# A change to a kernel

A Trainium2 kernel in raw Bass for eight cores. Each change is traced through the code before it is run; then its result is given, and at the end why.

## The inputs

From the reference program:

~~~python
kernel_name = 'mk_conv_seq_d1_conv_nchw256_4ce75c'
_drawn_inputs = setup_inputs
def setup_inputs(seed: int = 0):
    np.random.seed(seed)
    _w = jnp.asarray
    def _rec_inputs():
        import jax
        import jax.numpy as jnp
        _gk = jax.random.key(seed)
        x = -0.0002928 + 1 * jax.random.normal(jax.random.fold_in(_gk, 1), (4, 256, 64, 64), jnp.float32)
        return x
    x = _rec_inputs()
    def _L0_conv_setup():
        import jax, jax.numpy as jnp
        import numpy as np
        EPS = 1e-05
        key = jax.random.key(seed)
        ks = jax.random.split(key, 6)
        B, C, H, W = (4, 256, 64, 64)
        Cr = C // 4
        return {'x': jax.random.normal(ks[0], (B, C, H, W), dtype=jnp.float32), 'gamma': jax.random.normal(ks[1], (1,), dtype=jnp.float32), 'w1': jax.random.normal(ks[2], (Cr, C), dtype=jnp.float32) * 0.05, 'b1': jax.random.normal(ks[3], (Cr,), dtype=jnp.float32) * 0.05, 'w2': jax.random.normal(ks[4], (C, Cr), dtype=jnp.float32) * 0.05, 'b2': jax.random.normal(ks[5], (C,), dtype=jnp.float32) * 0.05}
    _L0_conv_all = _L0_conv_setup()
    _L0_conv_in = {k: v for k, v in _L0_conv_all.items() if k in ('gamma', 'w1', 'b1', 'w2', 'b2', )}
    del _L0_conv_all
    return {
        "x": x,
        "L0_conv_gamma": _L0_conv_in["gamma"],
        "L0_conv_w1": _L0_conv_in["w1"],
        "L0_conv_b1": _L0_conv_in["b1"],
        "L0_conv_w2": _L0_conv_in["w2"],
        "L0_conv_b2": _L0_conv_in["b2"],
    }
def setup_inputs(seed=0):
    import zlib
    import numpy as np
    out = dict(_drawn_inputs(seed))
    spreads = {}
    factors = {'L0_conv_w1': 3.122}
    for name, (base, spread) in spreads.items():
        noise = np.random.default_rng([zlib.crc32(name.encode()), seed]).standard_normal(out[name].shape)
        drawn = base * np.exp(spread * noise) if base else spread * noise
        out[name] = jnp.asarray(drawn.astype(out[name].dtype))
    for name, factor in factors.items():
        out[name] = (out[name] * factor).astype(out[name].dtype)
    return out
~~~

## The kernel

This version passes the check below. Parts that the changes do not touch are left out, as marked.

~~~python
import math
from collections import namedtuple
from contextlib import ExitStack
import numpy as np
import concourse.bass as bass
from concourse import mybir
F32 = mybir.dt.float32
F16 = mybir.dt.float16
I32 = mybir.dt.int32
ALU = mybir.AluOpType
ACT = mybir.ActivationFunctionType
AX = mybir.AxisListType
CORES = 8
P = 128
BLK = 512
TPB = BLK // P
RING = 4
EXPONENTS = 2
LAG = 4
E_SLOTS = 6
Z_COPIES = 2
EPS = 1e-5
XS = 6
ES = 13
ZS = ES + 12
VAR_SAFE = 1e-3
Tile = namedtuple("Tile", "k kind row blk t v acc first last o kept taken pair bank before")
GROUP = 2
PAIR_TILES = 2
def block_order(NB):
    QB = NB // 2
    columns = [b for i in range(QB) for b in (i, QB + i)]
    return [columns[1], columns[0]] + columns[2:]
def tile_order(NB, NT, CH, slots):
    QB, QT = NB // 2, NT // 2
# ... lines 36 to 40 left out
    own0 = None
    def add(kind, row, blk, t, pv=False, first=False, last=False, kept=(), taken=(), pair=None):
        nonlocal v, o
        other = kind == "other"
        k = len(tiles)
        bank = k % RING if own0 is None else (k - own0) % (RING - 1)
        tiles.append(Tile(k, kind, row, blk, t, v if pv else None, len(accs) if pv else None, first, last,
                          o if other else None, kept, taken, pair, bank, holds.get(bank)))
        holds[bank] = tiles[-1]
        v += pv
        o += other
    def turn(b):
        for k in range(CH):
            add("turn", b, None, k)
# ... lines 55 to 95 left out
def attention_gate_kernel(nc, xt, xq, gamma, w1t, b1, w2t, b2, out):
    NB, _, _, C = xt.shape
    N = NB * BLK
    NT = N // P
    QB, QT = NB // 2, NT // 2
    NQ = N // 2
    R = w1t.shape[1]
    CH = C // P
    assert CH == 2 and NB == 8 and GROUP == 2
    KEEP_SLOTS = 32
    KEEP_COLS = PAIR_TILES * P
# ... lines 107 to 109 left out
    TILES = len(tiles)
    by_v = [tile for tile in tiles if tile.v is not None]
    turns = [tile for tile in tiles if tile.kind == "turn"]
    others = [tile for tile in tiles if tile.o is not None]
    ends = {tile.k: tile for tile in by_v if tile.last}
    keeping = {tile.k: n for n, tile in enumerate(tile for tile in tiles if tile.kept)}
    OTHERS = len(others)
    PER_GROUP = GROUP * NB
    GROUPS = OTHERS // PER_GROUP
    OWN0 = TILES - QB * TPB
    OWN_ACC0 = len(accs) - QB
    PAIR0 = others[-1].k + 1
    PAIRS = (OWN0 - PAIR0) // (2 * TPB)
    TURNED = 2 * CH
    EXP_SLOTS = PER_GROUP + 2
    W_LAG = PER_GROUP + 1
    z_copy, z_prior, newest = {}, {}, {}
    for tile in by_v:
        z_copy[tile.v] = tile.t % Z_COPIES
        z_prior[tile.v] = newest.get((tile.blk, z_copy[tile.v]))
        newest[tile.blk, z_copy[tile.v]] = tile.v
    def column(row):
        return place[row // TPB] * TPB + row % TPB
    with ExitStack() as ctx:
        def sb(name, shape, dt):
            return ctx.enter_context(nc.sbuf_tensor(name, shape, dt))
        def sem(name):
            return ctx.enter_context(nc.semaphore(name))
        xh = sb("xh", [P, CH, N], F16)
        xl = sb("xl", [P, CH, N], F16)
        xTh = sb("xTh", [P, NT, C], F16)
        xTl = sb("xTl", [P, NT, C], F16)
        store = sb("store", [P, EXP_SLOTS, BLK], F32)
        x_in = store[:, 0:NB * TPB * C // BLK, :].rearrange("p s n -> p (s n)").rearrange("p (i t c) -> p i t c", i=NB, t=TPB)
# ... lines 144 to 148 left out
        zsum = sb("zsum", [P, Z_COPIES, NQ], F32)
        shift = sb("shift", [P, NQ], F16)
        TURN_SLOTS = 3
        keep = sb("keep", [P, KEEP_SLOTS, KEEP_COLS], F32)
        xTn = keep[:, 0:TURN_SLOTS * TPB * C // KEEP_COLS, :].rearrange("p s n -> p (s n)").rearrange(
            "p (u t c) -> p u t c", u=TURN_SLOTS, t=TPB)
        s_mem = keep[:, 0:2 * TPB * BLK // KEEP_COLS, :].rearrange("p s n -> p (s n)").rearrange(
            "p (u t n) -> p u t n", u=2, t=TPB)
        t_ring = sb("t_ring", [P, EXPONENTS, BLK], F32)
        e_ring = sb("e_ring", [P, E_SLOTS, BLK], F32)
        eh_ring = sb("eh_ring", [P, RING, BLK], F16)
        el_ring = sb("el_ring", [P, RING, BLK], F16)
        s_wide = eh_ring[:].rearrange("p i (t j) -> p i t j", t=TPB)
        searched = e_ring[:, 0:TPB * C // BLK, :].rearrange("p s n -> p (s n)").rearrange("p (t c) -> p t c", t=TPB)
        identf = sb("identf", [P, P], F32)
        identh = sb("identh", [P, P], F16)
        ones = sb("ones", [P, 1], F32)
        ones16 = sb("ones16", [P, 1], F16)
        zones = sb("zones", [P, 1], F32)
        stats = sb("stats", [P, NT, 6], F32)
        mv = sb("mv", [P, NT, 2], F32)
        ve = sb("ve", [P, NT], F32)
        half = sb("half", [P, NT], F32)
        r0 = sb("r0", [P, NT], F32)
        r1 = sb("r1", [P, NT], F32)
        r2 = sb("r2", [P, NT], F32)
        r3 = sb("r3", [P, NT], F32)
        rs = sb("rs", [P, NT], F32)
# ... lines 177 to 188 left out
        rz = sb("rz", [P, TPB], F32)
        rz_pair = sb("rz_pair", [P, 2, TPB], F16)
# ... lines 191 to 210 left out
        ps = ctx.enter_context(nc.psum_tensor("ps", [P, 8, BLK], F32))
        ACC = RING
        SIDE = RING - 1
        SUM_BANK, MIN_BANK = 7, 6
        W_COL, H_COL, Z_COL = TPB, TPB + NT, TPB + NT + 1
        def side_bank(i):
            return SIDE if i < QB - 1 else 1
        def acc_bank(n):
            return ACC + CH * (n % 2)
# ... lines 220 to 222 left out
        consts = sem("consts")
# ... lines 224 to 254 left out
        row_exp = sem("row_exp")
        sub_done = sem("sub_done")
        copy_done = sem("copy_done")
        eh_done = sem("eh_done")
        e_done = sem("e_done")
        el_done = sem("el_done")
        z_zero = sem("z_zero")
        z_added = [sem(f"z_added{s}") for s in range(E_SLOTS)]
        pv_done = sem("pv_done")
        acc_done = sem("acc_done")
        zrow_done = sem("zrow_done")
        rzrow_done = sem("rzrow_done")
        w_done = sem("w_done")
        zs_done = sem("zs_done")
        rz_done = sem("rz_done")
        zb_done = sem("zb_done")
        cn_done = sem("cn_done")
        rchain = sem("rchain")
        wh_cast = sem("wh_cast")
        wl_cast = sem("wl_cast")
        wcol_ps = sem("wcol_ps")
        wh_done = sem("wh_done")
        wp_done = sem("wp_done")
# ... lines 278 to 290 left out
        def normalised(i):
            return (norm_act, i + 1) if i < 2 else (norm_done, i - 1)
        def added(v):
            return z_added[v % E_SLOTS], 16 * (v // E_SLOTS + 1)
        def wait_apart(eng, *waits):
            for s, value in waits:
                eng.wait_ge(s, value)
            eng.sem_inc(passed, 1)
        def copies_by(tile):
            if tile.pair is not None:
                return len(keeping) + tile.pair * TPB + tile.t + 1
            return len(keeping) + PAIRS * TPB + tile.blk * (TPB - 1) + min(tile.t + 1, TPB - 1)
        def cols(blk):
            return slice(blk * BLK, (blk + 1) * BLK)
        @block.sync
        def _(sp):
            for i, b in enumerate(prepared):
                sp.dma_start(x_in[:, i], xt[b]).then_inc(x_ld[i], 16)
            sp.dma_start(w1T[:], w1t.rearrange("(k p) r -> p k r", p=P)).then_inc(par_in, 16)
            sp.dma_start(w2T[:], w2t).then_inc(par_in, 16)
            sp.dma_start(b1c[:], b1.rearrange("(r a) -> r a", a=1)).then_inc(par_in, 16)
            with nc.allow_non_contiguous_dma(reason="a few hundred bytes"):
                sp.dma_start(b2c[:], b2.rearrange("(k p) -> p k", p=P)).then_inc(par_in, 16)
            sp.dma_start(gam[:], gamma.rearrange("(a g) -> a g", a=1).broadcast_to([P, 1])).then_inc(par_in, 16)
            wait_apart(sp, (w_done, OTHERS))
            for j in range(QB):
                sp.dma_start(y[:, j], xq[j]).then_inc(y_ld[j], 16)
            for j in [*range(QB - 2), QB - 1, QB - 2]:
                if j == QB - 1:
                    wait_apart(sp, (y_pool, CH))
                    sp.dma_start(out[j], y[:, j]).then_inc(y_out, 16)
                    continue
                for k in range(CH):
                    wait_apart(sp, (y_done, j * CH + k + 1))
                    sp.dma_start(out[j][:, k], y[:, j, k]).then_inc(y_out, 16)
            sp.wait_ge(y_out, 16 * (CH * (QB - 1) + 1))
        @block.gpsimd
        def _(pool):
            nc.gpsimd.memset(identf[:], 0.0).then_inc(consts, 1)
            nc.gpsimd.memset(half[:], -0.5).then_inc(consts, 1)
            nc.gpsimd.memset(ones[:], 1.0).then_inc(consts, 1)
            nc.gpsimd.memset(ones16[:], 1.0).then_inc(consts, 1)
            nc.gpsimd.memset(zones[:], float(2.0 ** -ZS)).then_inc(consts, 1)
            pool.wait_ge(consts, 5)
            nc.gpsimd.affine_select(out=identf[:], in_=identf[:], compare_op=ALU.not_equal, fill=1.0, base=0,
                                    pattern=[[-1, P]], channel_multiplier=1).then_inc(consts, 1)
            def power(n):
                pool.wait_ge(ve_done, n + 1)
                s = slice(2 * n * TPB, 2 * (n + 1) * TPB)
                nc.gpsimd.tensor_tensor(r0[:, s], ve[:, s], half[:, s], ALU.pow).then_inc(pow_done, 1)
            def low_transposed(i):
                wait_apart(pool, (xTh_done, i + 1))
                n = prepared[i] * TPB
                nc.gpsimd.tensor_tensor(xTl[:, n:n + TPB, :], xTn[:, i % TURN_SLOTS], xTh[:, n:n + TPB, :], ALU.subtract
                                        ).then_inc(xTl_done, 1)
            def add_sums(tile):
                v = tile.v
                prior = (z_zero, 1) if z_prior[v] is None else added(z_prior[v])
                wait_apart(pool, (e_done, v + 1), prior)
                nc.gpsimd.dma_start(zsum[:, z_copy[v], cols(tile.blk)], e_ring[:, v % E_SLOTS, :], accum_op=ALU.add
                                    ).then_inc(z_added[v % E_SLOTS], 16)
            nc.gpsimd.memset(zsum[:], 0.0).then_inc(z_zero, 1)
            power(0)
            power(1)
            low_transposed(0)
            power(2)
            power(3)
            low_transposed(1)
            for tile in tiles[TURNED:]:
                if tile.kind == "turn" and tile.t == CH - 1:
                    low_transposed(place[tile.row])
                if tile.v is not None:
                    add_sums(tile)
            wait_apart(pool, (y_ld[QB - 1], 16))
            for k in range(CH):
                wait_apart(pool, (gated, k + 1))
                nc.gpsimd.tensor_tensor(y[:, QB - 1, k, :], y[:, QB - 1, k, :], weight[:, cols(k)], ALU.add
                                        ).then_inc(y_pool, 1)
        @block.scalar
        def _(act):
            act.wait_ge(consts, 6)
            nc.scalar.copy(identh[:], identf[:]).then_inc(par_done, 1)
            def normalise(i):
                act.wait_ge(rs_done, 1)
                for t in range(TPB):
                    n = i * TPB + t
                    last = nc.scalar.activation(xTn[:, i, t, :], x_in[:, i, t, :], ACT.Identity, bias=offset[:, n:n + 1],
                                                scale=rs[:, n:n + 1])
                last.then_inc(norm_act, 1)
            def high_transposed(i):
                act.wait_ge(*normalised(i))
                n = prepared[i] * TPB
                nc.scalar.copy(xTh[:, n:n + TPB, :], xTn[:, i % TURN_SLOTS]).then_inc(xTh_done, 1)
            def high(tile):
                act.wait_ge(s_ready, tile.k + 1)
                nc.scalar.copy(xh[:, tile.t, cols(tile.row)], ps[:, tile.bank, :]).then_inc(xh_done, 1)
            def shifts(i):
                act.wait_ge(turned_ps, i + 1)
                nc.scalar.copy(shift[:, cols(i)], ps[:, ACC + i, :]).then_inc(shift_done, 1)
            for i in range(2):
                normalise(i)
# ... lines 392 to 395 left out
            high_transposed(2)
            act.wait_ge(par_in, 16 * 5)
            nc.scalar.mul(nb2[:], b2c[:], -1.0).then_inc(par_done, 1)
            act.wait_ge(xs_ps, 1)
            nc.scalar.copy(x_row[:], ps[0:1, SUM_BANK, :].rearrange("p (t c) -> p t c", t=CH)).then_inc(xrow_done, 1)
            act.wait_ge(shifts_final, 1)
            for i in range(QB):
                shifts(i)
            def keep_rows(tile):
                if tile.o == PER_GROUP:
                    act.wait_ge(xTl_done, NB)
                if not tile.kept:
                    return
                act.wait_ge(s_ready, tile.k + 1)
                pair, slot = tile.kept[0]
                n = len(tile.kept)
                a = (pair * PAIR_TILES % TPB) * P
                step = tile.kept[1][1] - slot if n > 1 else 1
                to = keep[:, slot:slot + step * (n - 1) + 1:step, :]
                frm = ps[:, tile.bank, a:a + n * KEEP_COLS].rearrange("p (s n) -> p s n", s=n)
                nc.scalar.copy(to, frm).then_inc(copy_done, 1)
            def row_exps(tile):
                g = tile.o // PER_GROUP
                act.wait_ge(s_ready, tile.k + 1)
                if tile.v is not None:
                    act.wait_ge(sub_done, tile.v + 1)
                if tile.o >= EXP_SLOTS:
                    act.wait_ge(w_done, tile.o - EXP_SLOTS + 1)
                elif tile.o < PER_GROUP:
                    act.wait_ge(*normalised(tile.o // 2))
                if g >= 2 and tile.o % PER_GROUP == 0:
                    act.wait_ge(zrow_done, g - 1)
                n = column(tile.row)
                nc.scalar.activation(store[:, tile.o % EXP_SLOTS, :], ps[:, tile.bank, :], ACT.Exp,
                                     bias=nbias[:, n:n + 1], scale=float(2.0 ** (-2 * XS)),
                                     accum_out=z_part[:, g % 2, tile.t, tile.blk:tile.blk + 1]).then_inc(row_exp, 1)
            def keep_scores(tile):
                act.wait_ge(s_ready, tile.k + 1)
                act.wait_ge(sub_done, tile.v + 1)
                if tile.pair is not None:
                    nc.scalar.copy(s_mem[:, tile.pair % 2, tile.t, :], ps[:, tile.bank, :]).then_inc(copy_done, 1)
                elif tile.t < TPB - 1:
                    later = slice((tile.t + 1) * P, BLK)
                    nc.scalar.copy(s_mem[:, tile.blk % 2, tile.t, later], ps[:, tile.bank, later]).then_inc(copy_done, 1)
            def exps(v):
                act.wait_ge(sub_done, v + 1)
                if v >= RING:
                    act.wait_ge(pv_done, v - RING + 1)
                nc.scalar.activation(eh_ring[:, v % RING, :], t_ring[:, v % EXPONENTS, :], ACT.Exp).then_inc(eh_done, 1)
                if v >= E_SLOTS:
                    act.wait_ge(el_done, v - E_SLOTS + 1)
                    act.wait_ge(*added(v - E_SLOTS))
                nc.scalar.activation(e_ring[:, v % E_SLOTS, :], t_ring[:, v % EXPONENTS, :], ACT.Exp).then_inc(e_done, 1)
            def high_weight(j):
                act.wait_ge(w_done, OTHERS)
                nc.scalar.copy(wh[:, cols(j)], weight[:, cols(j)]).then_inc(wh_cast, 1)
            for tile in tiles[TURNED:]:
                if tile.kind == "turn":
                    high(tile)
                    if tile.t == CH - 1 and place[tile.row] + 1 < NB:
                        high_transposed(place[tile.row] + 1)
                if tile.kind == "direct":
                    keep_scores(tile)
                if tile.v is not None:
                    exps(tile.v)
                if tile.kind == "other":
                    row_exps(tile)
                    keep_rows(tile)
                if 0 <= tile.k - (OWN0 - 2 * NB) < NB:
                    high_weight(tile.k - (OWN0 - 2 * NB))
                if tile.k == OWN0 + 2:
                    act.wait_ge(wcol_ps, 1)
                    nc.scalar.copy(w_pair[:, :, 0], ps[:, SIDE, W_COL:W_COL + NT]).then_inc(wh_done, 1)
            act.wait_ge(h_ps, 1)
            nc.scalar.activation(hid[:], ps[0:R, SIDE, H_COL:H_COL + 1], ACT.Relu, bias=b1c[:], scale=1.0 / N
                                 ).then_inc(hid_done, 1)
            act.wait_ge(z_ps, 1)
            for k in range(CH):
                nc.scalar.activation(ez[:, k:k + 1], ps[:, SIDE, Z_COL + k:Z_COL + k + 1], ACT.Exp, bias=nb2[:, k:k + 1],
                                     scale=-1.0).then_inc(ez_done, 1)
            act.wait_ge(gchain, 6)
            act.wait_ge(wl_cast, NB)
            for k in range(CH):
                nc.scalar.activation(weight[:, cols(k)], cacc[:, k, cols(QB - 1)], ACT.Copy, scale=gcw[:, k:k + 1]
                                     ).then_inc(gated, 1)
        @block.vector
        def _(dve):
            count = [0]
            def chained(ins):
                count[0] += 1
                ins.then_inc(dchain, 1)
                dve.wait_ge(dchain, count[0])
            def statistics(i):
                dve.wait_ge(x_ld[i], 16)
                for t in range(TPB):
                    last = nc.vector.bn_stats(stats[:, i * TPB + t, :], x_in[:, i, t, :])
                last.then_inc(st_done, 1)
            def variances(i):
                dve.wait_ge(st_done, i + 1)
                for t in range(i * TPB, (i + 1) * TPB):
                    last = nc.vector.bn_aggr(mv[:, t, :], stats[:, t, :])
                last.then_inc(ag_done, 1)
            def guarded(n):
                dve.wait_ge(ag_done, 2 * (n + 1))
                s = slice(2 * n * TPB, 2 * (n + 1) * TPB)
                nc.vector.tensor_scalar(ve[:, s], mv[:, s, 1], EPS, None, ALU.add).then_inc(ve_done, 1)
            def inverse_roots(i, j):
                s = slice(i * TPB, j * TPB)
                dve.wait_ge(pow_done, j // 2)
                dve.wait_ge(ve_done, j // 2)
                chained(nc.vector.tensor_tensor(r1[:, s], r0[:, s], r0[:, s], ALU.mult))
                chained(nc.vector.tensor_tensor(r2[:, s], r1[:, s], ve[:, s], ALU.mult))
                chained(nc.vector.tensor_scalar(r3[:, s], r2[:, s], -0.5 * 2 ** XS, 1.5 * 2 ** XS, ALU.mult, ALU.add))
                chained(nc.vector.tensor_tensor(rs[:, s], r3[:, s], r0[:, s], ALU.mult))
            def tokens(to, i):
                for t in range(TPB):
                    n = i * TPB + t
                    last = nc.vector.tensor_scalar(to[:, t, :], x_in[:, i, t, :], mv[:, n, 0:1], rs[:, n:n + 1],
                                                   ALU.subtract, ALU.mult)
                return last
            def normalise(i):
                if i >= TURN_SLOTS:
                    before = i - TURN_SLOTS
                    dve.wait_ge(xTl_done, before + 1)
                    dve.wait_ge(s_ready, turns[before * CH + CH - 1].k + 1)
                tokens(xTn[:, i % TURN_SLOTS], i).then_inc(norm_done, 1)
            def low_channels(tile):
                dve.wait_ge(xh_done, place[tile.row] * CH + tile.t + 1)
                nc.vector.tensor_tensor(xl[:, tile.t, cols(tile.row)], ps[:, tile.bank, :], xh[:, tile.t, cols(tile.row)],
                                        ALU.subtract).then_inc(xl_done, 1)
            dve.wait_ge(consts, 6)
            for i in range(2):
                statistics(i)
            for i in range(2):
                variances(i)
            guarded(0)
            for i in range(2, NB):
                statistics(i)
                if i == 2:
                    inverse_roots(0, 2)
                    s = slice(0, 2 * TPB)
                    nc.vector.scalar_tensor_tensor(offset[:, s], mv[:, s, 0], -1.0, rs[:, s], ALU.mult, ALU.mult
                                                   ).then_inc(rs_done, 1)
                else:
                    variances(i - 1)
                    if i % 2 == 0:
# ... lines 542 to 561 left out
            with dve.If_ne(search, 0):
                dve.wait_ge(dchain, count[0])
                for i in range(NB):
# ... lines 565 to 567 left out
                    dve.wait_ge(mx_turn, i + 1)
                    nc.vector.tensor_copy(xh[:, :, cols(prepared[i])], ps[:, ACC:ACC + CH, :]).then_inc(mx_xh, 1)
                for r in range(NT):
                    n = column(r)
# ... lines 572 to 588 left out
            def sub(tile):
                dve.wait_ge(s_ready, tile.k + 1)
                if tile.o is not None and tile.o < PER_GROUP and tile.t == 0:
                    dve.wait_ge(shift_done, tile.blk + 1)
                if tile.v >= EXPONENTS:
                    dve.wait_ge(e_done, tile.v - EXPONENTS + 1)
                nc.vector.scalar_tensor_tensor(t_ring[:, tile.v % EXPONENTS, :], ps[:, tile.bank, :], float(2.0 ** (-2 * XS)),
                                               shift[:, cols(tile.blk)], ALU.mult, ALU.subtract).then_inc(sub_done, 1)
            def low_part(v):
                dve.wait_ge(e_done, v + 1)
                if v >= RING:
                    dve.wait_ge(pv_done, v - RING + 1)
                nc.vector.tensor_tensor(el_ring[:, v % RING, :], e_ring[:, v % E_SLOTS, :], eh_ring[:, v % RING, :],
                                        ALU.subtract).then_inc(el_done, 1)
            def add_context(tile):
                n, bank = tile.acc, acc_bank(tile.acc)
                dve.wait_ge(pv_done, tile.v + 1)
                to = cacc[:, :, cols(tile.blk)]
                if n < QB:
                    nc.vector.tensor_copy(to, ps[:, bank:bank + CH, :]).then_inc(acc_done, 1)
                else:
                    dve.wait_ge(acc_done, n)
                    nc.vector.tensor_tensor(to, to, ps[:, bank:bank + CH, :], ALU.add).then_inc(acc_done, 1)
            def row_sums(g):
                dve.wait_ge(row_exp, (g + 1) * PER_GROUP)
                nc.vector.tensor_reduce(z_row[:, g % 2, :], z_part[:, g % 2], AX.X, ALU.add).then_inc(zrow_done, 1)
                dve.wait_ge(zrow_done, g + 1)
                nc.vector.reciprocal(rz_row[:, g % 2, :], z_row[:, g % 2, :]).then_inc(rzrow_done, 1)
                dve.wait_ge(rzrow_done, g + 1)
            def add_weight(tile):
                g = tile.o // PER_GROUP
                to = weight[:, cols(tile.blk)]
                frm = store[:, tile.o % EXP_SLOTS, :]
                if tile.o:
                    dve.wait_ge(w_done, tile.o)
                if g == 0 and tile.t == 0:
                    nc.vector.tensor_scalar(to, frm, rz_row[:, 0, 0:1], None, ALU.mult).then_inc(w_done, 1)
                else:
                    nc.vector.scalar_tensor_tensor(to, frm, rz_row[:, g % 2, tile.t:tile.t + 1], to, ALU.mult, ALU.add
                                                   ).then_inc(w_done, 1)
            def own_sums(i):
                dve.wait_ge(zs_done, i + 1)
                nc.vector.reciprocal(rz[:], ps[:, side_bank(i), 0:TPB]).then_inc(rchain, 1)
                dve.wait_ge(rchain, 3 * i + 1)
                nc.vector.tensor_copy(rz_pair[:, 0, :], rz[:]).then_inc(rchain, 1)
                dve.wait_ge(rchain, 3 * i + 2)
                nc.vector.tensor_tensor(rz_pair[:, 1, :], rz[:], rz_pair[:, 0, :], ALU.subtract).then_inc(rchain, 1)
                dve.wait_ge(rchain, 3 * i + 3)
                if i:
                    dve.wait_ge(zb_done, i)
                nc.vector.tensor_copy(rz_wide[:].rearrange("p a t j -> p (a t) j"),
                                      rz_pair[:].rearrange("p a t -> p (a t)").unsqueeze(2).broadcast_to([P, 2 * TPB, P])
                                      ).then_inc(rz_done, 1)
            def normalise_context(i):
                dve.wait_ge(zb_done, i + 1)
                dve.wait_ge(acc_done, OWN_ACC0 + i + 1)
                for k in range(CH):
                    to = cacc[:, k, cols(i)]
                    nc.vector.scalar_tensor_tensor(to, to, float(2.0 ** -(XS + ZS)), ps[:, side_bank(i), :], ALU.mult, ALU.mult,
                                                   accum_out=csum[:, k, i:i + 1]).then_inc(cn_done, 1)
            def low_weight(j):
                dve.wait_ge(wh_cast, j + 1)
                nc.vector.tensor_tensor(wl[:, cols(j)], weight[:, cols(j)], wh[:, cols(j)], ALU.subtract).then_inc(wl_cast, 1)
            waiting = None
            for k in range(TURNED, TILES + LAG + 2):
                tile = tiles[k] if k < TILES else None
                if tile is not None and tile.v is not None:
                    sub(tile)
                if waiting is not None:
                    low_part(waiting)
                waiting = tile.v if tile is not None else None
                if k - LAG - 1 in ends:
                    add_context(ends[k - LAG - 1])
# ... lines 662 to 674 left out
                if k == OWN0 + 3:
                    dve.wait_ge(wh_done, 1)
                    nc.vector.tensor_tensor(w_pair[:, :, 1], ps[:, SIDE, W_COL:W_COL + NT], w_pair[:, :, 0], ALU.subtract
                                            ).then_inc(wp_done, 1)
                if k == OWN0 + TPB + 1:
                    dve.wait_ge(o_ps, 1)
                    nc.vector.tensor_reduce(osum[:], ps[:, SIDE, 0:2 * CH].rearrange("p (k a) -> p k a", k=CH),
                                            AX.X, ALU.add).then_inc(gchain, 1)
                    nc.vector.tensor_copy(xsum[:], ps[:, SIDE, 2 * CH:3 * CH]).then_inc(xsum_done, 1)
                    dve.wait_ge(gchain, 1)
                    dve.wait_ge(xsum_done, 1)
                    nc.vector.scalar_tensor_tensor(base[:], osum[:], float(2.0 ** -XS), xsum[:], ALU.mult, ALU.add
                                                   ).then_inc(gchain, 1)
                after = k - LAG - OWN0
                if after > TPB and after % TPB == 1 and after // TPB <= QB - 1:
                    own_sums(after // TPB - 1)
                if after == QB * TPB - 1:
                    own_sums(QB - 1)
                if after > TPB and after % TPB == 3 and after // TPB <= QB - 1:
                    normalise_context(after // TPB - 1)
            normalise_context(QB - 1)
            dve.wait_ge(cn_done, QB * CH)
            nc.vector.tensor_reduce(ctot[:], csum[:], AX.X, ALU.add).then_inc(gchain, 1)
            dve.wait_ge(gchain, 3)
            nc.vector.tensor_tensor(pool_in[:], ctot[:], base[:], ALU.add).then_inc(pin_done, 1)
            dve.wait_ge(ez_done, CH)
            nc.vector.tensor_scalar(ez1[:], ez[:], 1.0, None, ALU.add).then_inc(gchain, 1)
            dve.wait_ge(gchain, 4)
            nc.vector.reciprocal(cw[:], ez1[:]).then_inc(gchain, 1)
            dve.wait_ge(gchain, 5)
            dve.wait_ge(par_in, 16 * 5)
            nc.vector.tensor_scalar(gcw[:], cw[:], gam[:], None, ALU.mult).then_inc(gchain, 1)
            dve.wait_ge(gchain, 6)
            for j in range(QB - 1):
                dve.wait_ge(y_ld[j], 16)
                for k in range(CH):
                    nc.vector.scalar_tensor_tensor(y[:, j, k, :], cacc[:, k, cols(j)], gcw[:, k:k + 1], y[:, j, k, :],
                                                   ALU.mult, ALU.add).then_inc(y_done, 1)
        @block.tensor
        def _(pe):
            def sums_x(i):
                pe.wait_ge(x_ld[i], 16)
                for t in range(0, TPB, CH):
                    last = nc.tensor.matmul(ps[0:1, SUM_BANK, :], ones[:], x_in[:, i, t:t + CH, :].rearrange("p t c -> p (t c)"),
                                            start=(i == 0 and t == 0), stop=(i == NB - 1 and t == TPB - CH))
                return last
            def turned_shifts(i):
                pe.wait_ge(wide_done, i + 1)
                for t in range(TPB):
                    last = nc.tensor.matmul(ps[:, ACC + i, t * P:(t + 1) * P], s_wide[:, i, t, :], identh[:],
                                            start=True, stop=True)
                last.then_inc(turned_ps, 1)
            def free_bank(tile):
# ... lines 728 to 738 left out
                if before.v is not None:
                    pe.wait_ge(sub_done, before.v + 1)
            def turned(tile):
                free_bank(tile)
                pe.wait_ge(*normalised(place[tile.row]))
                for t in range(TPB):
                    last = nc.tensor.transpose(ps[:, tile.bank, t * P:(t + 1) * P],
                                               xTn[:, place[tile.row] % TURN_SLOTS, t, tile.t * P:(tile.t + 1) * P], identf[:])
                last.then_inc(s_ready, 1)
# ... lines 748 to 770 left out
            def flipped(tile):
                free_bank(tile)
                pe.wait_ge(copy_done, len(keeping) + (tile.pair + 1) * TPB)
                for i in range(TPB):
                    last = nc.tensor.transpose(ps[:, tile.bank, i * P:(i + 1) * P],
                                               s_mem[:, tile.pair % 2, i, tile.t * P:(tile.t + 1) * P], identf[:])
                last.then_inc(s_ready, 1)
            def context(tile):
                bank = acc_bank(tile.acc)
                pe.wait_ge(el_done, tile.v + 1)
                if tile.first and tile.acc >= 2:
                    pe.wait_ge(acc_done, tile.acc - 1)
                if tile.v == 0:
                    pe.wait_ge(xTl_done, 1)
                    pe.wait_ge(shift_done, QB)
                if tile.o == 2 * PER_GROUP:
                    pe.wait_ge(xTl_done, NB)
                for k in range(CH):
                    for a, c in ((xTh, eh_ring), (xTl, eh_ring), (xTh, el_ring)):
                        last = nc.tensor.matmul(ps[:, bank + k, :], a[:, tile.row, k * P:(k + 1) * P], c[:, tile.v % RING, :],
                                                start=(tile.first and a is xTh and c is eh_ring),
                                                stop=(tile.last and c is el_ring))
                last.then_inc(pv_done, 1)
            def gather_sums(i):
                for s in range(Z_COPIES):
                    pe.wait_ge(*added(newest[i, s]))
                if i == QB - 1:
                    pe.wait_ge(sub_done, by_v[-1].v)
                    pe.wait_ge(copy_done, copies_by(by_v[-1]))
                elif i:
                    pe.wait_ge(cn_done, CH * i)
                else:
                    pe.wait_ge(gchain, 1)
                    pe.wait_ge(xsum_done, 1)
                for t in range(TPB):
                    for s in range(Z_COPIES):
                        last = nc.tensor.matmul(ps[:, side_bank(i), t:t + 1], zsum[:, s, i * BLK + t * P:i * BLK + (t + 1) * P],
                                                zones[:], start=(s == 0), stop=(s == Z_COPIES - 1))
                last.then_inc(zs_done, 1)
            def spread_sums(i):
                pe.wait_ge(rz_done, i + 1)
                for t in range(TPB):
                    for a in range(2):
                        last = nc.tensor.matmul(ps[:, side_bank(i), t * P:(t + 1) * P], rz_wide[:, a, t, :], identh[:],
                                                start=(a == 0), stop=(a == 1))
                last.then_inc(zb_done, 1)
            def weight_columns():
                pe.wait_ge(wl_cast, NB)
                pe.wait_ge(sub_done, tiles[OWN0 - 1].v + 1)
                for t in range(NT):
                    for w in (wh, wl):
                        last = nc.tensor.matmul(ps[:, SIDE, W_COL + t:W_COL + t + 1], w[:, t * P:(t + 1) * P], ones16[:],
                                                start=(w is wh), stop=(w is wl))
                last.then_inc(wcol_ps, 1)
            def other_sums():
                pe.wait_ge(wp_done, 1)
                for k in range(CH):
                    o = 2 * k
                    for t in range(NT):
                        nc.tensor.matmul(ps[:, SIDE, o:o + 2], xTh[:, t, k * P:(k + 1) * P], w_pair[:, t, :],
                                         start=(t == 0), stop=False)
                        last = nc.tensor.matmul(ps[:, SIDE, o:o + 1], xTl[:, t, k * P:(k + 1) * P], w_pair[:, t, 0:1],
                                                start=False, stop=(t == NT - 1))
                for k in range(CH):
                    for t in range(CH):
                        last = nc.tensor.matmul(ps[:, SIDE, 2 * CH + k:2 * CH + k + 1], x_row[0:1, t, k * P:(k + 1) * P],
                                                ones[0:1, :], start=(t == 0), stop=(t == CH - 1))
                last.then_inc(o_ps, 1)
            pe.wait_ge(consts, 6)
            for i in range(4):
                sums_x(i)
            for tile in tiles[:TURNED]:
                turned(tile)
            for i in range(4, NB):
                last = sums_x(i)
            last.then_inc(xs_ps, 1)
            pe.wait_ge(vmin_done, 1)
            nc.tensor.matmul(ps[0:1, MIN_BANK, 0:P], vmin[:], identf[:], start=True, stop=True).then_inc(vminT, 1)
            wait_apart(pe, (flag_done, 1))
            search = pe.alloc_register("search_pe")
# ... lines 851 to 872 left out
            for k in range(TURNED, TILES + LAG):
                if k < TILES:
                    if tiles[k].kind == "turn":
                        turned(tiles[k])
                    elif tiles[k].kind == "flip":
                        flipped(tiles[k])
                    else:
                        scores(tiles[k])
                if k == TURNED + GROUP - 1:
                    pe.wait_ge(par_done, 1)
                    pe.wait_ge(xrow_done, 1)
                    for i in range(QB):
                        turned_shifts(i)
                after = k - LAG - OWN0
                if k - LAG == TILES - 1:
                    gather_sums(QB - 1)
                done = tiles[k - LAG]
                if done.v is not None:
                    context(done)
                if k == OWN0 + 1:
                    weight_columns()
                if k == OWN0 + TPB:
                    other_sums()
                if after >= TPB and after % TPB == 0:
                    gather_sums(after // TPB - 1)
                if after >= TPB and after % TPB == 2:
                    spread_sums(after // TPB - 1)
            spread_sums(QB - 1)
            pe.wait_ge(pin_done, 1)
            for k in range(CH):
                last = nc.tensor.matmul(ps[0:R, SIDE, H_COL:H_COL + 1], w1T[:, k, :], pool_in[:, k:k + 1],
                                        start=(k == 0), stop=(k == CH - 1))
            last.then_inc(h_ps, 1)
            pe.wait_ge(hid_done, 1)
            for k in range(CH):
                last = nc.tensor.matmul(ps[:, SIDE, Z_COL + k:Z_COL + k + 1], w2T[:, k * P:(k + 1) * P], hid[:],
                                        start=True, stop=True)
            last.then_inc(z_ps, 1)
def kernel(x, L0_conv_gamma, L0_conv_w1, L0_conv_b1, L0_conv_w2, L0_conv_b2):
# ... lines 912 to 914 left out
    B, C, H, W = x.shape
    N = H * W
    NB, QB, CH = N // BLK, N // BLK // 2, C // P
# ... lines 918 to 932 left out
    args = [nc.dram_tensor(name, a.shape, mybir.dt.from_np(a.dtype), kind="ExternalInput").ap()
            for name, a in in_maps[0].items()]
    out = nc.dram_tensor("out", in_maps[0]["xq"].shape, F32, kind="ExternalOutput").ap()
# ... lines 936 to 941 left out
~~~

## The check

Each version is built for the chip and then run in the instruction-level simulator with its race detector on. The run must end, and the outputs must be finite and agree with the reference within bounds. A version can fail by a data race, a semaphore race, a deadlock, NaN or inf, wrong values, a read of memory that it has not written, or a refusal by the build. The simulator fills memory that was never written with NaN and refuses most reads of bytes that still belong to an earlier tile.

## Change 1, to the kernel above

~~~diff
--- before.py
+++ after.py
@@ -23,6 +23,7 @@
 XS = 6
 ES = 13
 ZS = ES + 12
+Z_DOWN, Z_FIT = 12, 5
 VAR_SAFE = 1e-3
 Tile = namedtuple("Tile", "k kind row blk t v acc first last o kept taken pair bank before")
 GROUP = 2
@@ -123,8 +124,11 @@
     TURNED = 2 * CH
     EXP_SLOTS = PER_GROUP + 2
     W_LAG = PER_GROUP + 1
+    Z_LATE = 2
     z_copy, z_prior, newest = {}, {}, {}
     for tile in by_v:
+        if tile.v >= len(by_v) - Z_LATE:
+            continue
         z_copy[tile.v] = tile.t % Z_COPIES
         z_prior[tile.v] = newest.get((tile.blk, z_copy[tile.v]))
         newest[tile.blk, z_copy[tile.v]] = tile.v
@@ -164,7 +168,8 @@
         identh = sb("identh", [P, P], F16)
         ones = sb("ones", [P, 1], F32)
         ones16 = sb("ones16", [P, 1], F16)
-        zones = sb("zones", [P, 1], F32)
+        zones = sb("zones", [P, 2], F16)
+        z_pair = sb("z_pair", [P, 2, BLK], F16)
         stats = sb("stats", [P, NT, 6], F32)
         mv = sb("mv", [P, NT, 2], F32)
         ve = sb("ve", [P, NT], F32)
@@ -265,6 +270,9 @@
         zrow_done = sem("zrow_done")
         rzrow_done = sem("rzrow_done")
         w_done = sem("w_done")
+        zt_done = sem("zt_done")
+        zh_done = sem("zh_done")
+        zl_done = sem("zl_done")
         zs_done = sem("zs_done")
         rz_done = sem("rz_done")
         zb_done = sem("zb_done")
@@ -330,8 +338,9 @@
             nc.gpsimd.memset(half[:], -0.5).then_inc(consts, 1)
             nc.gpsimd.memset(ones[:], 1.0).then_inc(consts, 1)
             nc.gpsimd.memset(ones16[:], 1.0).then_inc(consts, 1)
-            nc.gpsimd.memset(zones[:], float(2.0 ** -ZS)).then_inc(consts, 1)
-            pool.wait_ge(consts, 5)
+            nc.gpsimd.memset(zones[:, 0:1], float(2.0 ** (Z_FIT - Z_DOWN))).then_inc(consts, 1)
+            nc.gpsimd.memset(zones[:, 1:2], float(2.0 ** -Z_DOWN)).then_inc(consts, 1)
+            pool.wait_ge(consts, 6)
             nc.gpsimd.affine_select(out=identf[:], in_=identf[:], compare_op=ALU.not_equal, fill=1.0, base=0,
                                     pattern=[[-1, P]], channel_multiplier=1).then_inc(consts, 1)
             def power(n):
@@ -359,7 +368,7 @@
             for tile in tiles[TURNED:]:
                 if tile.kind == "turn" and tile.t == CH - 1:
                     low_transposed(place[tile.row])
-                if tile.v is not None:
+                if tile.v in z_copy:
                     add_sums(tile)
             wait_apart(pool, (y_ld[QB - 1], 16))
             for k in range(CH):
@@ -368,7 +377,7 @@
                                         ).then_inc(y_pool, 1)
         @block.scalar
         def _(act):
-            act.wait_ge(consts, 6)
+            act.wait_ge(consts, 7)
             nc.scalar.copy(identh[:], identf[:]).then_inc(par_done, 1)
             def normalise(i):
                 act.wait_ge(rs_done, 1)
@@ -446,6 +455,12 @@
                     act.wait_ge(el_done, v - E_SLOTS + 1)
                     act.wait_ge(*added(v - E_SLOTS))
                 nc.scalar.activation(e_ring[:, v % E_SLOTS, :], t_ring[:, v % EXPONENTS, :], ACT.Exp).then_inc(e_done, 1)
+            def high_sums(i):
+                act.wait_ge(zt_done, i + 1)
+                if i:
+                    act.wait_ge(zs_done, i)
+                nc.scalar.activation(z_pair[:, 0, :], zsum[:, 0, cols(i)], ACT.Copy, scale=float(2.0 ** -Z_FIT)
+                                     ).then_inc(zh_done, 1)
             def high_weight(j):
                 act.wait_ge(w_done, OTHERS)
                 nc.scalar.copy(wh[:, cols(j)], weight[:, cols(j)]).then_inc(wh_cast, 1)
@@ -463,9 +478,12 @@
                     keep_rows(tile)
                 if 0 <= tile.k - (OWN0 - 2 * NB) < NB:
                     high_weight(tile.k - (OWN0 - 2 * NB))
+                if tile.k >= OWN0 and (tile.k - OWN0 - 7) % TPB == 0 and tile.k >= OWN0 + 7:
+                    high_sums((tile.k - OWN0 - 7) // TPB)
                 if tile.k == OWN0 + 2:
                     act.wait_ge(wcol_ps, 1)
                     nc.scalar.copy(w_pair[:, :, 0], ps[:, SIDE, W_COL:W_COL + NT]).then_inc(wh_done, 1)
+            high_sums(QB - 1)
             act.wait_ge(h_ps, 1)
             nc.scalar.activation(hid[:], ps[0:R, SIDE, H_COL:H_COL + 1], ACT.Relu, bias=b1c[:], scale=1.0 / N
                                  ).then_inc(hid_done, 1)
@@ -523,7 +541,7 @@
                 dve.wait_ge(xh_done, place[tile.row] * CH + tile.t + 1)
                 nc.vector.tensor_tensor(xl[:, tile.t, cols(tile.row)], ps[:, tile.bank, :], xh[:, tile.t, cols(tile.row)],
                                         ALU.subtract).then_inc(xl_done, 1)
-            dve.wait_ge(consts, 6)
+            dve.wait_ge(consts, 7)
             for i in range(2):
                 statistics(i)
             for i in range(2):
@@ -626,13 +644,24 @@
                 else:
                     nc.vector.scalar_tensor_tensor(to, frm, rz_row[:, g % 2, tile.t:tile.t + 1], to, ALU.mult, ALU.add
                                                    ).then_inc(w_done, 1)
+            def whole_sums(i):
+                for s in range(Z_COPIES):
+                    dve.wait_ge(*added(newest[i, s]))
+                nc.vector.tensor_tensor(zsum[:, 0, cols(i)], zsum[:, 0, cols(i)], zsum[:, 1, cols(i)], ALU.add
+                                        ).then_inc(zt_done, 1)
+            def low_sums(i):
+                dve.wait_ge(zh_done, i + 1)
+                nc.vector.scalar_tensor_tensor(z_pair[:, 1, :], zsum[:, 0, cols(i)], float(2.0 ** -Z_FIT), z_pair[:, 0, :],
+                                               ALU.mult, ALU.subtract).then_inc(zl_done, 1)
             def own_sums(i):
                 dve.wait_ge(zs_done, i + 1)
                 nc.vector.reciprocal(rz[:], ps[:, side_bank(i), 0:TPB]).then_inc(rchain, 1)
                 dve.wait_ge(rchain, 3 * i + 1)
-                nc.vector.tensor_copy(rz_pair[:, 0, :], rz[:]).then_inc(rchain, 1)
+                up = float(2.0 ** (ZS - Z_DOWN))
+                nc.vector.tensor_scalar(rz_pair[:, 0, :], rz[:], up, None, ALU.mult).then_inc(rchain, 1)
                 dve.wait_ge(rchain, 3 * i + 2)
-                nc.vector.tensor_tensor(rz_pair[:, 1, :], rz[:], rz_pair[:, 0, :], ALU.subtract).then_inc(rchain, 1)
+                nc.vector.scalar_tensor_tensor(rz_pair[:, 1, :], rz[:], up, rz_pair[:, 0, :], ALU.mult, ALU.subtract
+                                               ).then_inc(rchain, 1)
                 dve.wait_ge(rchain, 3 * i + 3)
                 if i:
                     dve.wait_ge(zb_done, i)
@@ -686,12 +715,21 @@
                     nc.vector.scalar_tensor_tensor(base[:], osum[:], float(2.0 ** -XS), xsum[:], ALU.mult, ALU.add
                                                    ).then_inc(gchain, 1)
                 after = k - LAG - OWN0
-                if after > TPB and after % TPB == 1 and after // TPB <= QB - 1:
+                if after >= 3 and after % TPB == 3 and after < QB * TPB - 1:
+                    whole_sums(after // TPB)
+                if after >= TPB and after % TPB == 0:
+                    low_sums(after // TPB - 1)
+                if after == QB * TPB - 4:
+                    whole_sums(QB - 1)
+                if after == QB * TPB - 2:
+                    low_sums(QB - 1)
+                if after > TPB and after % TPB == 2 and after // TPB <= QB - 1:
                     own_sums(after // TPB - 1)
-                if after == QB * TPB - 1:
+                if after > 2 * TPB and after % TPB == 0:
+                    normalise_context(after // TPB - 2)
+                if after == QB * TPB:
                     own_sums(QB - 1)
-                if after > TPB and after % TPB == 3 and after // TPB <= QB - 1:
-                    normalise_context(after // TPB - 1)
+                    normalise_context(QB - 2)
             normalise_context(QB - 1)
             dve.wait_ge(cn_done, QB * CH)
             nc.vector.tensor_reduce(ctot[:], csum[:], AX.X, ALU.add).then_inc(gchain, 1)
@@ -792,20 +830,22 @@
                                                 stop=(tile.last and c is el_ring))
                 last.then_inc(pv_done, 1)
             def gather_sums(i):
-                for s in range(Z_COPIES):
-                    pe.wait_ge(*added(newest[i, s]))
+                pe.wait_ge(zl_done, i + 1)
                 if i == QB - 1:
-                    pe.wait_ge(sub_done, by_v[-1].v)
+                    pe.wait_ge(el_done, by_v[-1].v + 1)
                     pe.wait_ge(copy_done, copies_by(by_v[-1]))
                 elif i:
                     pe.wait_ge(cn_done, CH * i)
                 else:
                     pe.wait_ge(gchain, 1)
                     pe.wait_ge(xsum_done, 1)
+                late = [tile.v % RING for tile in by_v[len(by_v) - Z_LATE:]] if i == QB - 1 else []
+                parts = [(z_pair[:, a, :], zones[:, 0:1]) for a in range(2)]
+                parts += [(ring[:, r, :], zones[:, 1:2]) for r in late for ring in (eh_ring, el_ring)]
                 for t in range(TPB):
-                    for s in range(Z_COPIES):
-                        last = nc.tensor.matmul(ps[:, side_bank(i), t:t + 1], zsum[:, s, i * BLK + t * P:i * BLK + (t + 1) * P],
-                                                zones[:], start=(s == 0), stop=(s == Z_COPIES - 1))
+                    for n, (part, one) in enumerate(parts):
+                        last = nc.tensor.matmul(ps[:, side_bank(i), t:t + 1], part[:, t * P:(t + 1) * P], one,
+                                                start=(n == 0), stop=(n == len(parts) - 1))
                 last.then_inc(zs_done, 1)
             def spread_sums(i):
                 pe.wait_ge(rz_done, i + 1)
@@ -836,7 +876,7 @@
                         last = nc.tensor.matmul(ps[:, SIDE, 2 * CH + k:2 * CH + k + 1], x_row[0:1, t, k * P:(k + 1) * P],
                                                 ones[0:1, :], start=(t == 0), stop=(t == CH - 1))
                 last.then_inc(o_ps, 1)
-            pe.wait_ge(consts, 6)
+            pe.wait_ge(consts, 7)
             for i in range(4):
                 sums_x(i)
             for tile in tiles[:TURNED]:
@@ -884,8 +924,6 @@
                     for i in range(QB):
                         turned_shifts(i)
                 after = k - LAG - OWN0
-                if k - LAG == TILES - 1:
-                    gather_sums(QB - 1)
                 done = tiles[k - LAG]
                 if done.v is not None:
                     context(done)
@@ -893,10 +931,11 @@
                     weight_columns()
                 if k == OWN0 + TPB:
                     other_sums()
-                if after >= TPB and after % TPB == 0:
+                if after >= TPB and after % TPB == 1:
                     gather_sums(after // TPB - 1)
-                if after >= TPB and after % TPB == 2:
+                if after >= TPB and after % TPB == 3:
                     spread_sums(after // TPB - 1)
+            gather_sums(QB - 1)
             spread_sums(QB - 1)
             pe.wait_ge(pin_done, 1)
             for k in range(CH):
~~~

### Trace

1. The hunks in order:
   - Constants `Z_DOWN, Z_FIT` and `Z_LATE` are added; the last two `by_v` tiles are left out of `z_copy`, `z_prior` and `newest`.
   - `zones` becomes [P,2] F16, and `z_pair` [P,2,512] F16 is new.
   - Semaphores `zt_done`, `zh_done` and `zl_done` are new.
   - Pool does one more memset; `consts` thresholds move to 6 (Pool) and 7 (ACT, DVE, PE).
   - Pool's `add_sums` is guarded by `tile.v in z_copy`.
   - ACT gains `high_sums`, which writes `z_pair[:,0]`.
   - DVE gains `whole_sums` (writes `zsum[:,0]`) and `low_sums` (writes `z_pair[:,1]`); `own_sums` rescales.
   - The DVE schedule by `after` is rewritten for `whole_sums`, `low_sums`, `own_sums` and `normalise_context`.
   - PE's `gather_sums` reads `z_pair`, and for the last block the rings; its waits change. `gather_sums` and `spread_sums` move to `after` residues 1 and 3, with the last gather after the loop.

2. `consts`. Pool increments on `identf`, `half`, `ones`, `ones16` and two `zones` memsets, six in all, then waits for 6; `affine_select` makes 7. ACT, DVE and PE wait for 7. The counts agree. The values 2^-7 and 2^-12 are normal in F16.

3. Space. `z_pair` adds 2*512*2 = 2048 bytes per partition and `zones` stays at 4 bytes. The printed large tensors are `xh`, `xl`, `xTh`, `xTl` at 16384 each, `store` 18*2048 = 36864, `zsum` 16384, `shift` 4096, `keep` 32768, `t_ring` 4096, `e_ring` 12288, and `eh_ring` and `el_ring` 4096 each, 180224 together. `cacc`, `weight`, `y`, `wh` and `wl` are declared in lines left out, some perhaps as views, so the total cannot be formed.

4. Skipped adds. Does an `exps` wait need an add that is no longer issued? `exps(v)` waits `added(v - 6)`; with V tiles the largest index is V-7, while the skipped ones are V-2 and V-1. No wait targets them. `newest[3, 0]` and `newest[3, 1]` become the t=0 and t=1 tiles of own block 3, both added.

5. The numbers for the end of the loops. `TPB` = 512/128 = 4, `NB == 8` is asserted, so QB = 4 and CH = 2. `OWN0 = TILES - 16`, LAG = 4, `after = k - 4 - OWN0`. PE runs k to TILES+3, so `after` reaches 15. DVE runs k to TILES+5, so `after` reaches 17.

6. First own block. DVE `after`=3 runs `whole_sums(0)`, giving `zt_done` 1. ACT at k=OWN0+7 runs `high_sums(0)`: it waits `zt_done` 1 and gives `zh_done` 1. DVE `after`=4 runs `low_sums(0)`, giving `zl_done` 1. PE `after`=5 runs `gather_sums(0)` with `zl_done` 1, `gchain` 1 and `xsum_done` 1; the last two come from DVE at k=OWN0+5. It gives `zs_done` 1. DVE `after`=6 runs `own_sums(0)`; PE `after`=7 runs `spread_sums(0)`, giving `zb_done` 1. Block 0 goes through so far.

7. Is `z_pair` reused safely for block 1? `high_sums(1)` waits `zs_done` 1, so the PE reads of slot 0 are over; `zs_done` 1 also follows `zl_done` 1, so the DVE read of slot 0 is over. `low_sums(1)` comes at DVE `after`=8, behind `own_sums(0)`, which waited `zs_done` 1. Both rewrites are ordered.

8. Now `normalise_context`. The new lines are `if after > 2 * TPB and after % TPB == 0: normalise_context(after // TPB - 2)` and, under `if after == QB * TPB`, `normalise_context(QB - 2)`. At `after`=8 the index would be 0, but 8 > 8 is false. At 12 the call is `normalise_context(1)`; at 16 it is `normalise_context(2)`, and the second condition calls `normalise_context(2)` again. After the loop comes `normalise_context(3)`. Block 0 is never normalised, and the removed line `after % TPB == 3`, which gave 7 -> 0, was its only other caller.

9. Who needs block 0's increments? `gather_sums(i)` keeps `elif i: pe.wait_ge(cn_done, CH * i)`. PE at `after`=9 runs `gather_sums(1)` and waits `cn_done >= 2`. Every `cn_done` increment sits in `normalise_context`, whose first call is now at DVE `after`=12 and concerns block 1.

10. Can DVE reach `after`=12 while PE stands at `after`=9 (k=OWN0+13)? Before that wait PE has issued the scores of own tile 13, and `gather_sums(1)` comes after `context(done)`. DVE at k=OWN0+14 begins with `sub` of own tile 14, waiting `s_ready` for a tile that PE issues only at k=OWN0+14. DVE stops there. Even past that, `own_sums(1)` at `after`=10 waits `zs_done` 2, which `gather_sums(1)` itself increments. And `normalise_context(1)` waits `zb_done` 2, from `spread_sums(1)` at PE `after`=11. PE therefore waits on DVE and DVE on PE, through three separate waits.

11. Could another engine raise `cn_done`? Its increment stands only in DVE's `normalise_context`, as far as the printed code shows; the lines left out in the DVE loop (662 to 674) lie before the `wh_done` part. The passing schedule paired `cn_done` 2 with block 0 at `after`=7, so a hidden extra increment is not consistent with the final wait `cn_done >= QB * CH` of 8. With the new calls that total is also 8, but only because block 2 is counted twice.

12. Later faults, never reached. `low_sums` has the condition `after >= TPB and after % TPB == 0` with no upper bound, so at DVE `after`=16 `low_sums(3)` runs again after `after`=14. That rewrites `z_pair[:,1]` while PE's `gather_sums(3)`, released by `zl_done` 4, may be reading it: unordered. Normalising block 2 twice and block 0 never would also give wrong values. Both lie behind the stop.

13. Does anything earlier fail? `whole_sums` waits for both copies through `added(newest[i, s])`, and each add chains on its prior, so the in-place write of `zsum[:,0]` follows all DMA adds of that block. The bodies of `free_bank` and `scores` are partly left out, but their tiles are unchanged. The matmul operands are F16 in SBUF on both sides, and the output goes to PSUM as before. No earlier fault shows.

14. Weighing: the missing `normalise_context(0)` leaves PE at `cn_done >= 2` on every schedule, before the second `low_sums(3)` or the doubled block 2 can matter. A space refusal stays possible but unsupported. The forecast is a deadlock between PE and DVE in the second own block.

Verdict before the run: it deadlocks (chance of passing: 3 in 100).

### Result

The version deadlocked.

~~~text
DeadlockException: Deadlock detected!
simulate(): machine quiescent with 21 timeline(s) still parked — deadlock:
  Core 0: PE waits for DVE, DVE waits for PE.
  The program has branches, so an instruction said to be still to come may never run.
  Core 0: PE is stuck at I-7353 (Matmult, kernel.py:847): cn_done (Sem166) is 0 and must be >= 2. DVE I-3890 (TensorScalarPtr, kernel.py:676) would add 1, but comes 23 instructions after I-3854, where DVE is stuck; 7 more instructions would add to it.
  Core 0: DVE is stuck at I-3854 (EventSemaphore, just before kernel.py:613): s_ready (Sem141) is 206 an
~~~

## Trying a fix

Steps 8 to 10 hold. PE's cn_done of 0 against 2 is gather_sums(1)'s wait; DVE's I-3890 is the late first normalise_context, and the s_ready line, cut after 206, is sub's wait. Step 12's second low_sums(3) and step 8's doubled block 2 need bounds too.

~~~diff
--- before.py
+++ after.py
@@ -718,5 +718,5 @@
                 if after >= 3 and after % TPB == 3 and after < QB * TPB - 1:
                     whole_sums(after // TPB)
-                if after >= TPB and after % TPB == 0:
+                if after >= TPB and after % TPB == 0 and after < QB * TPB:
                     low_sums(after // TPB - 1)
                 if after == QB * TPB - 4:
@@ -726,5 +726,5 @@
                 if after > TPB and after % TPB == 2 and after // TPB <= QB - 1:
                     own_sums(after // TPB - 1)
-                if after > 2 * TPB and after % TPB == 0:
+                if after >= 2 * TPB and after % TPB == 0 and after < QB * TPB:
                     normalise_context(after // TPB - 2)
                 if after == QB * TPB:
~~~

Blocks 0 and 1 are normalised at DVE steps 8 and 12, before PE's gathers at 9 and 13; block 2 follows at 16 and block 3 after the loop, so cn_done ends at 8. low_sums then runs four times, each rewrite of z_pair behind zs_done through zh_done. The scales still multiply to 2^25. What remains is a race or a range fault tied to left-out lines, which looks unlikely. Chance of passing: 90 in 100.

The patched version passed the check.

The run confirms that the three waits resolve and the outputs agree with the reference; on a chip it was not run. The patch cures the fault and gives up nothing of the change: each block is normalised once, and `low_sums` runs once per block. Neither bound was tested alone. Deleting the second `normalise_context(QB - 2)` call, instead of bounding the first condition at `QB * TPB`, would also remove the doubled block.

## Why change 1 failed

The deciding rule comes from the code: a wait can never be met when the increments it needs lie behind the waiter itself. Before the change, `normalise_context(0)` at `after` = 7 stood on DVE ahead of the PE gather of block 1 at `after` = 8, and that order protected the wait. A chip would hang too (not run); the Trainium skill's page "Debugging Trainium Hangs" names unsatisfiable semaphore waits as a cause.

The trace in hindsight. Steps 8 to 10 decided it, and they hold. Step 4's t=0 and t=1 rest on the left-out tile order, and step 11 partly on left-out DVE lines; the eight increments that the message reports bear step 11 out. The space doubt of step 3 is settled, since the program was built and simulated.

Step 12's second `low_sums(3)` and the doubled block 2 never showed in a run, because both lay behind the stop. The bound `after < QB * TPB` on both conditions removes them from the patched version.

To carry over. When a pipeline step is moved to a later trip, evaluate its condition at the first trip for index 0 and at the last trip for a repeated index, and check that the producing engine can reach the calls that each wait on its semaphore counts, without needing anything that the waiting engine issues only after that wait.
